# A change to a kernel

A Trainium2 kernel in Tile for eight cores. Each change is traced through the code before it is run; then its result is given, and at the end why.

## The inputs

From the reference program:

~~~python
kernel_name = 'mk_sandwich_d1_jaxref_r8_ff4196'
~~~

The reference program's inputs, by name, type and shape, before any split over the cores:

~~~text
L0_attn_x: bfloat16 [16, 512, 128]
L0_attn_Wq: bfloat16 [128, 128]
L0_attn_Wk: bfloat16 [128, 128]
L0_attn_Wv: bfloat16 [128, 128]
L0_attn_Wo: bfloat16 [128, 128]
L0_attn_W_down_kv: bfloat16 [128, 32]
L0_attn_W_up_k: bfloat16 [32, 128]
L0_attn_W_up_v: bfloat16 [32, 128]
L0_ffn_wq: bfloat16 [128, 128]
L0_ffn_wk: bfloat16 [128, 128]
L0_ffn_wv: bfloat16 [128, 128]
L0_ffn_wo: bfloat16 [128, 128]
L0_ffn_w_router: bfloat16 [128, 8]
L0_ffn_wg: bfloat16 [8, 128, 384]
L0_ffn_wu: bfloat16 [8, 128, 384]
L0_ffn_wd: bfloat16 [8, 384, 128]
L0_ffn_g1: bfloat16 [128]
L0_ffn_g2: bfloat16 [128]
~~~

## The kernel

This version passes the check below.

~~~python
import numpy as np
from concourse import mybir
F32 = mybir.dt.float32
BF16 = mybir.dt.bfloat16
F16 = mybir.dt.float16
ALU = mybir.AluOpType
ACTF = mybir.ActivationFunctionType
AX = mybir.AxisListType
P = "L0_attn_"
Q = "L0_ffn_"
def input_shard_spec():
    return {"L0_attn_x": (("core_a", "core_b", "hbm"), None, None)}
def _tables():
    t = np.arange(512, dtype=np.float64) - 256.0
    ep = np.broadcast_to(np.exp(1e-4 * t), (128, 512))
    em = np.broadcast_to(np.exp(-1e-4 * t), (128, 512))
    k = np.arange(128)[:, None]
    q = np.arange(128)[None, :]
    cfix = np.minimum(1.0, np.exp(-2e-4 * (k - q)))
    p = np.arange(128)
    mask = ((p[:, None] % 32) // 8 == np.arange(4)[None, :]).astype(np.float64)
    ones = (p % 32 == 8).astype(np.float64)[:, None]
    first = np.concatenate([ep, em, cfix, mask, ones], axis=1).astype(np.float32)
    inv = 1.0 / 10000.0 ** (np.arange(0, 8, 2, dtype=np.float32) / 8)
    ang = np.arange(512, dtype=np.float32)[None, :] * inv[p % 4][:, None]
    rope = np.concatenate([np.cos(ang), np.sin(ang)], axis=1).astype(np.float32)
    sel = np.zeros((128, 4, 128), np.float16)
    pat = np.zeros((128, 4, 128), np.float16)
    for i in range(4):
        for j in range(4):
            for d in range(8):
                sel[32 * i + 8 * j + d, j, 32 * i + d] = 1.0
                pat[32 * i + 8 * j + d, j, 32 * i + 8] = -0.35
    half = np.concatenate([np.eye(128, dtype=np.float16), sel.reshape(128, 512), pat.reshape(128, 512)], axis=1)
    return np.ascontiguousarray(first), np.ascontiguousarray(rope), np.ascontiguousarray(half)
def kernel(tc, ins, outs):
    nc = tc.nc
    V, G, A, T = nc.vector, nc.gpsimd, nc.scalar, nc.tensor
    out = outs[0]
    first_np, rope_np, half_np = _tables()
    d_first = nc.inline_tensor(first_np, name="tab_first")
    d_rope = nc.inline_tensor(rope_np, name="tab_rope")
    d_half = nc.inline_tensor(half_np, name="tab_half")
    from contextlib import ExitStack
    with ExitStack() as es:
        cp = es.enter_context(tc.sbuf_pool(name="const", bufs=1))
        wp = es.enter_context(tc.sbuf_pool(name="work", bufs=2))
        pp = es.enter_context(tc.psum_pool(name="psum", bufs=1))
        def ct(shape, dt, name):
            return cp.tile(shape, dt, name=name, tag=name)
        def wt(shape, dt, tag, bufs=2):
            return wp.tile(shape, dt, name=tag, tag=tag, bufs=bufs)
        def ps(tag, shape, dt=F32, bufs=1):
            return pp.tile(shape, dt, name=tag, tag=tag, bufs=bufs)
        xt = ct([128, 8, 128], BF16, "xt")
        xin = ins[P + "x"]
        for b in range(2):
            for h in range(2):
                eng = nc.sync if h == 0 else nc.scalar
                eng.dma_start(
                    out=xt[:, 4 * b + 2 * h : 4 * b + 2 * h + 2, :],
                    in_=xin[b, 256 * h : 256 * h + 256, :].rearrange("(c p) d -> p c d", p=128),
                )
        tab16 = ct([128, 1152], F16, "tab16")
        G.dma_start(out=tab16[:], in_=d_half[:, :])
        ident = tab16[:, 0:128]
        wk = ct([128, 128], BF16, "wk")
        wv = ct([128, 128], BF16, "wv")
        wdn = ct([128, 32], BF16, "wdn")
        wq = ct([128, 128], BF16, "wq")
        wuk = ct([32, 128], BF16, "wuk")
        wuv = ct([32, 128], BF16, "wuv")
        for t, n in ((wk, "Wk"), (wv, "Wv"), (wdn, "W_down_kv"), (wq, "Wq"), (wuk, "W_up_k"), (wuv, "W_up_v")):
            nc.sync.dma_start(out=t[:], in_=ins[P + n][:, :])
        tab32 = ct([128, 1157], F32, "tab32")
        nc.scalar.dma_start(out=tab32[:], in_=d_first[:, :])
        Ep, Em = tab32[:, 0:512], tab32[:, 512:1024]
        cfix = tab32[:, 1024:1152]
        kmask = tab32[:, 1152:1156]
        onesr = tab32[:, 1156:1157]
        wo1 = ct([128, 128], BF16, "wo1")
        wo2 = ct([128, 128], BF16, "wo2")
        for t, n in ((wo1, P + "Wo"), (wo2, Q + "wo")):
            src = ins[n][:, :].rearrange("(i j d) n -> j i d n", i=4, j=4)
            for j in range(4):
                nc.sync.dma_start(out=t[32 * j : 32 * j + 32, :], in_=src[j])
        rope = ct([128, 1024], F32, "rope")
        nc.sync.dma_start(out=rope[:], in_=d_rope[:, :])
        cosT, sinT = rope[:, 0:512], rope[:, 512:1024]
        w2 = {}
        for n in ("wq", "wk", "wv"):
            w2[n] = ct([128, 128], BF16, "w2" + n)
            nc.sync.dma_start(out=w2[n][:], in_=ins[Q + n][:, :])
        gg = ct([128, 2], BF16, "gg")
        nc.sync.dma_start(out=gg[:, 0:1], in_=ins[Q + "g1"][:].rearrange("(p o) -> p o", o=1))
        nc.sync.dma_start(out=gg[:, 1:2], in_=ins[Q + "g2"][:].rearrange("(p o) -> p o", o=1))
        wr = ct([128, 8], BF16, "wr")
        nc.sync.dma_start(out=wr[:], in_=ins[Q + "w_router"][:, :])
        wg = ct([128, 8, 384], BF16, "wg")
        wu = ct([128, 8, 384], BF16, "wu")
        wd = ct([128, 8, 3, 128], BF16, "wd")
        nc.sync.dma_start(out=wg[:], in_=ins[Q + "wg"][:, :, :].rearrange("x d h -> d x h"))
        nc.sync.dma_start(out=wu[:], in_=ins[Q + "wu"][:, :, :].rearrange("x d h -> d x h"))
        for hc in range(3):
            nc.sync.dma_start(
                out=wd[:, :, hc, :], in_=ins[Q + "wd"][:, 128 * hc : 128 * hc + 128, :].rearrange("x p d -> p x d")
            )
        nhalf = ct([128, 8], F32, "nhalf")
        G.memset(nhalf[:], -0.5)
        wuvp = ct([32, 4, 4, 8], BF16, "wuvp")
        G.tensor_copy(out=wuvp[:], in_=wuv[:].rearrange("p (i j d) -> p j i d", i=4, j=4))
        wvp = ct([128, 4, 4, 8], BF16, "wvp")
        G.tensor_copy(out=wvp[:], in_=w2["wv"][:].rearrange("p (i j d) -> p j i d", i=4, j=4))
        rot = {}
        for n in ("wq", "wk"):
            rot[n] = ct([128, 16, 8], BF16, "rot" + n)
            src = w2[n][:].rearrange("p (h e) -> p h e", e=8)
            G.tensor_scalar(rot[n][:, :, 0:4], src[:, :, 4:8], -1.0, None, ALU.mult)
            G.tensor_copy(out=rot[n][:, :, 4:8], in_=src[:, :, 0:4])
        gf = ct([128, 2], F32, "gf")
        G.tensor_copy(out=gf[:], in_=gg[:])
        identb = ct([128, 128], BF16, "identb")
        V.tensor_copy(out=identb[:], in_=ident)
        wkv = ct([128, 128], F16, "wkv")
        wkvT = ct([128, 128], F16, "wkvT")
        V.tensor_tensor(wkv[:], wk[:], wv[:], ALU.add)
        pt = ps("mm", [128, 512], F16, 2)
        T.transpose(pt[:, 0:128], wkv[:], ident)
        V.tensor_copy(out=wkvT[:], in_=pt[:, 0:128])
        acomp = ct([128, 32], F16, "acomp")
        pm = ps("mm", [128, 512], F32, 2)
        T.matmul(pm[:, 0:32], wkvT[:], wdn[:], start=True, stop=True)
        V.tensor_copy(out=acomp[:], in_=pm[:, 0:32])
        recall = ct([128, 2, 2, 64], F32, "recall")
        def ln_stats(mv, srcs, tag):
            for c, s in enumerate(srcs):
                st = wt([128, 6], F32, "st", 4)
                V.bn_stats(st[:], s)
                V.bn_aggr(mv[:, c, :], st[:])
        def power(dst, src, n):
            G.tensor_tensor(dst, src, nhalf[:, 0:n], ALU.pow)
        x1 = ct([128, 8, 128], F32, "x1")
        yv = ct([128, 8, 128], F32, "yv")
        hv = ct([128, 8, 128], F32, "hv")
        res = ct([128, 8, 128], BF16, "res")
        SC1 = 1.0 / (float(np.sqrt(np.float32(128.0))) + 1e-8)
        SC2 = float(8 ** -0.5)
        def transpose_to(dst, src, n, scale=None):
            pt = ps("mm", [128, 512], F16, 2)
            for c in range(n):
                T.transpose(pt[:, 128 * c : 128 * c + 128], src[:, c, :], ident)
            if scale is None:
                V.tensor_copy(out=dst, in_=pt[:, 0 : 128 * n])
            else:
                V.tensor_scalar(dst, pt[:, 0 : 128 * n], scale, None, ALU.mult)
        ynTs = {}
        def layer1(b):
            xb = xt[:, 4 * b : 4 * b + 4, :]
            mv = wt([128, 4, 2], F32, "mv")
            ln_stats(mv, [xb[:, c, :] for c in range(4)], "a")
            ve = wt([128, 4], F32, "ve")
            G.tensor_scalar(ve[:], mv[:, :, 1], 1e-5, None, ALU.add)
            r = wt([128, 4], F32, "r")
            power(r[:], ve[:], 4)
            xn = wt([128, 4, 128], F16, "xn")
            for c in range(4):
                V.tensor_scalar(xn[:, c, :], xb[:, c, :], mv[:, c, 0:1], r[:, c : c + 1], ALU.subtract, ALU.mult)
            xnT = wt([128, 512], F16, "xnT")
            transpose_to(xnT[:], xn, 4)
            pl = ps("mm", [128, 512], F32, 2)
            T.matmul(pl[0:32, :], acomp[:], xnT[:], start=True, stop=True)
            latT = wt([32, 512], F16, "latT")
            V.tensor_copy(out=latT[:], in_=pl[0:32, :])
            pk = ps("mm", [128, 512], F32, 2)
            T.matmul(pk[:], wuk[:], latT[:], start=True, stop=True)
            kk = []
            for s, e in enumerate((Ep, Em)):
                kc = wt([128, 512], F16, "kc")
                V.tensor_tensor(kc[:], pk[:], e, ALU.mult)
                km = wt([128, 4, 512], F16, "km%d" % s)
                for j in range(4):
                    V.tensor_scalar(km[:, j, :], kc[:], kmask[:, j : j + 1], None, ALU.mult)
                kk.append(km)
            pq = ps("mm", [128, 512], F32, 2)
            T.matmul(pq[:], wq[:], xnT[:], start=True, stop=True)
            qq = []
            for s, e in enumerate((Em, Ep)):
                qs = wt([128, 512], F16, "qs%d" % s)
                V.tensor_tensor(qs[:], pq[:], e, ALU.mult)
                qq.append(qs)
            pv_ = ps("mm", [128, 512], F32, 2)
            for c in range(4):
                T.matmul(pv_[:, 128 * c : 128 * c + 128], latT[:, 128 * c : 128 * c + 128], wuvp[:].rearrange("p a b c -> p (a b c)"), start=True, stop=True)
            v1 = wt([128, 4, 16, 9], F16, "v1")
            G.memset(v1[:, :, :, 8:9], 1.0)
            V.tensor_copy(out=v1[:].rearrange("p c s e -> p (c s) e")[:, :, 0:8], in_=pv_[:].rearrange("p (a e) -> p a e", e=8))
            o1 = wt([128, 4, 128], F16, "o")
            for hh in range(2):
                pv = ps("pv", [128, 4, 8, 9], F32, 1)
                started = False
                for jj in range(2):
                    j = 2 * hh + jj
                    for c in range(4):
                        for ip in range(2):
                            sc = ps("sc", [128, 2, 512], F32, 2)
                            for u in range(2):
                                i = 2 * ip + u
                                rows = slice(32 * i, 32 * i + 32)
                                kc_ = slice(128 * c, 128 * c + 128)
                                T.matmul(sc[:, u, 128 * c : 512], kk[0][rows, j, kc_], qq[0][rows, 128 * c : 512], start=True, stop=True)
                                if c:
                                    T.matmul(sc[:, u, 0 : 128 * c], kk[1][rows, j, kc_], qq[1][rows, 0 : 128 * c], start=True, stop=True)
                            dg = sc[:, :, 128 * c : 128 * c + 128]
                            V.tensor_tensor(dg, dg, cfix.unsqueeze(1).to_broadcast([128, 2, 128]), ALU.mult)
                            pr = wt([128, 2, 512], BF16, "pr", 4)
                            A.activation(pr[:], sc[:], ACTF.Exp, scale=SC1)
                            for u in range(2):
                                i = 2 * ip + u
                                for qc in range(4):
                                    T.matmul(
                                        pv[:, qc, jj * 4 + i, :], pr[:, u, 128 * qc : 128 * qc + 128], v1[:, c, j * 4 + i, :],
                                        start=not started, stop=(c == 3), skip_group_check=True,
                                    )
                                    started = True
                rc = recall[:, 0, b, 32 * hh : 32 * hh + 32].rearrange("p (q s) -> p q s", q=4)
                V.reciprocal(rc, pv[:, :, :, 8])
                V.tensor_tensor(
                    o1[:].rearrange("p c (h s e) -> p c h s e", h=2, e=8)[:, :, hh],
                    pv[:, :, :, 0:8], rc.unsqueeze(3).to_broadcast([128, 4, 8, 8]), ALU.mult,
                )
            oT = wt([128, 512], F16, "oT")
            transpose_to(oT[:], o1, 4)
            pa = ps("mm", [128, 512], F32, 2)
            for c in range(4):
                T.matmul(pa[:, 128 * c : 128 * c + 128], oT[:, 128 * c : 128 * c + 128], wo1[:], start=True, stop=True)
            mv = wt([128, 4, 2], F32, "mv")
            ln_stats(mv, [pa[:, 128 * c : 128 * c + 128] for c in range(4)], "b")
            ve = wt([128, 4], F32, "ve")
            G.tensor_scalar(ve[:], mv[:, :, 1], 1e-5, None, ALU.add)
            r = wt([128, 4], F32, "r")
            power(r[:], ve[:], 4)
            t1 = wt([128, 4, 128], F32, "t1")
            for c in range(4):
                V.tensor_scalar(t1[:, c, :], pa[:, 128 * c : 128 * c + 128], mv[:, c, 0:1], r[:, c : c + 1], ALU.subtract, ALU.mult)
            x1b = x1[:, 4 * b : 4 * b + 4, :]
            V.tensor_tensor(x1b, t1[:], xb, ALU.add)
            mv2 = wt([128, 4, 2], F32, "mv2")
            ln_stats(mv2, [x1b[:, c, :] for c in range(4)], "c")
            ve2 = wt([128, 2, 4], F32, "ve2")
            G.tensor_scalar(ve2[:, 0, :], mv2[:, :, 1], 1e-5, None, ALU.add)
            G.tensor_scalar(ve2[:, 1, :], mv2[:, :, 1], 1.0 + 1e-6, 1e-11, ALU.mult, ALU.add)
            r2 = wt([128, 2, 4], F32, "r2")
            power(r2[:].rearrange("p a b -> p (a b)"), ve2[:].rearrange("p a b -> p (a b)"), 8)
            yn = wt([128, 4, 128], F16, "yn")
            for c in range(4):
                V.tensor_scalar(yn[:, c, :], x1b[:, c, :], mv2[:, c, 0:1], r2[:, 1, c : c + 1], ALU.subtract, ALU.mult)
                G.tensor_scalar(yv[:, 4 * b + c, :], x1b[:, c, :], mv2[:, c, 0:1], r2[:, 0, c : c + 1], ALU.subtract, ALU.mult)
            ynT = wt([128, 512], F16, "ynT")
            transpose_to(ynT[:], yn, 4, gf[:, 0:1])
            ynTs[b] = ynT
        hnTs = {}
        def layer2(b):
            ynT = ynTs[b]
            rp = {}
            for n in ("wk", "wq"):
                pa = ps("mm", [128, 512], F32, 2)
                T.matmul(pa[:], w2[n][:], ynT[:], start=True, stop=True)
                ta = wt([128, 512], F32, "ta")
                V.tensor_tensor(ta[:], pa[:], cosT, ALU.mult)
                pb = ps("mm", [128, 512], F32, 2)
                T.matmul(pb[:], rot[n][:].rearrange("p a b -> p (a b)"), ynT[:], start=True, stop=True)
                tb = wt([128, 512], F32, "tb")
                V.tensor_tensor(tb[:], pb[:], sinT, ALU.mult)
                z = wt([128, 512], F16, "rp" + n)
                V.tensor_tensor(z[:], ta[:], tb[:], ALU.add)
                rp[n] = z
            kmx = wt([128, 1], F32, "kmx")
            V.tensor_reduce(kmx[:], rp["wk"][:], AX.X, ALU.max, apply_absolute_value=True)
            mst = wt([128, 512], F16, "mst")
            V.tensor_scalar(mst[:], tab16[:, 640:1152], kmx[:, 0:1], None, ALU.mult)
            qab = wt([128, 512], F16, "qab")
            V.scalar_tensor_tensor(qab[:], rp["wq"][:], -1.0, rp["wq"][:], ALU.mult, ALU.max)
            kx = wt([128, 4, 512], F16, "kx")
            qx = wt([128, 4, 512], F16, "qx")
            for j in range(4):
                sel = tab16[:, 128 + 128 * j : 256 + 128 * j]
                pe_ = ps("mm", [128, 512], F32, 2)
                T.matmul(pe_[:], sel, rp["wk"][:], start=True, stop=True)
                V.tensor_scalar(kx[:, j, :], pe_[:], onesr, None, ALU.add)
                pe_ = ps("mm", [128, 512], F32, 2)
                T.matmul(pe_[:], sel, rp["wq"][:], start=True, stop=False)
                T.matmul(pe_[:], mst[:, 128 * j : 128 * j + 128], qab[:], start=False, stop=True)
                V.tensor_copy(out=qx[:, j, :], in_=pe_[:])
            pv_ = ps("mm", [128, 512], F32, 2)
            for c in range(4):
                T.matmul(pv_[:, 128 * c : 128 * c + 128], ynT[:, 128 * c : 128 * c + 128], wvp[:].rearrange("p a b c -> p (a b c)"), start=True, stop=True)
            v2 = wt([128, 4, 16, 9], F16, "v1")
            G.memset(v2[:, :, :, 8:9], 1.0)
            V.tensor_copy(out=v2[:].rearrange("p c s e -> p (c s) e")[:, :, 0:8], in_=pv_[:].rearrange("p (a e) -> p a e", e=8))
            hnT = wt([128, 512], F16, "hnT")
            hnTs[b] = hnT
            for qh in range(2):
                q0 = 256 * qh
                banks = []
                for c in range(2 * qh + 1):
                    banks.append([(c, 0, 0, 256), (c, 1, 256, 256)])
                    banks.append([(c, 2, 0, 256), (c, 3, 256, 256)])
                cl = 2 * qh + 1
                banks.append([(cl, j, 128 * j, 128) for j in range(4)])
                pv = ps("pv", [128, 2, 16, 9], F32, 1)
                started = False
                for bk in banks:
                    for ip in range(2):
                        sc = ps("sc", [128, 2, 512], F32, 2)
                        for u in range(2):
                            i = 2 * ip + u
                            rows = slice(32 * i, 32 * i + 32)
                            for c, j, off, w in bk:
                                qs = q0 + 256 - w
                                T.matmul(sc[:, u, off : off + w], kx[rows, j, 128 * c : 128 * c + 128], qx[rows, j, qs : qs + w], start=True, stop=True)
                        pr = wt([128, 2, 512], BF16, "pr", 4)
                        A.activation(pr[:], sc[:], ACTF.Exp, scale=SC2)
                        c0, _, _, w0 = bk[0]
                        n = len(bk)
                        if c0 >= 2 * qh:
                            dv = pr[:].rearrange("p u (n w) -> p u n w", n=n)[:, :, :, 0:128]
                            G.affine_select(
                                out=dv, in_=dv, pattern=[[0, 2], [0, n], [1, 128]], compare_op=ALU.is_ge, fill=0.0, base=0, channel_multiplier=-1
                            )
                        for u in range(2):
                            i = 2 * ip + u
                            for c, j, off, w in bk:
                                for qi in range(2):
                                    if qi < 2 - w // 128:
                                        continue
                                    o = off + 128 * (qi - (2 - w // 128))
                                    T.matmul(
                                        pv[:, qi, j * 4 + i, :], pr[:, u, o : o + 128], v2[:, c, j * 4 + i, :],
                                        start=not started, stop=(c == 2 * qh + qi), skip_group_check=True,
                                    )
                                    started = True
                rc = recall[:, 1, b, 32 * qh : 32 * qh + 32].rearrange("p (q s) -> p q s", q=2)
                V.reciprocal(rc, pv[:, :, :, 8])
                o2 = wt([128, 2, 128], F16, "o2")
                V.tensor_tensor(
                    o2[:].rearrange("p c (s e) -> p c s e", e=8),
                    pv[:, :, :, 0:8], rc.unsqueeze(3).to_broadcast([128, 2, 16, 8]), ALU.mult,
                )
                oT = wt([128, 256], F16, "o2T")
                transpose_to(oT[:], o2, 2)
                pa = ps("mm", [128, 512], F32, 2)
                for c in range(2):
                    T.matmul(pa[:, 128 * c : 128 * c + 128], oT[:, 128 * c : 128 * c + 128], wo2[:], start=True, stop=True)
                ch = 4 * b + 2 * qh
                hb = hv[:, ch : ch + 2, :]
                V.tensor_tensor(hb, pa[:, 0:256].rearrange("p (c d) -> p c d", d=128), yv[:, ch : ch + 2, :], ALU.add)
                mv = wt([128, 2, 2], F32, "mvh")
                ln_stats(mv, [hb[:, c, :] for c in range(2)], "d")
                ms = wt([128, 2], F32, "ms")
                V.tensor_tensor(ms[:], mv[:, :, 0], mv[:, :, 0], ALU.mult)
                V.scalar_tensor_tensor(ms[:], ms[:], 1e-6, mv[:, :, 1], ALU.add, ALU.add)
                rr = wt([128, 2], F32, "rr")
                power(rr[:], ms[:], 2)
                hn = wt([128, 2, 128], F16, "hn")
                for c in range(2):
                    V.tensor_scalar(hn[:, c, :], hb[:, c, :], rr[:, c : c + 1], None, ALU.mult)
                transpose_to(hnT[:, q0 : q0 + 256], hn, 2, gf[:, 1:2])
        def moe(b):
            hnT = hnTs[b]
            pl = ps("mm", [128, 512], F32, 2)
            for c in range(4):
                T.matmul(pl[:, 8 * c : 8 * c + 8], hnT[:, 128 * c : 128 * c + 128], wr[:], start=True, stop=True)
            lg = wt([128, 4, 8], F32, "lg")
            V.tensor_copy(out=lg[:], in_=pl[:, 0:32].rearrange("p (c x) -> p c x", x=8))
            m1 = wt([128, 4], F32, "m1")
            V.tensor_reduce(m1[:], lg[:], AX.X, ALU.max)
            m1b = m1[:].unsqueeze(2).to_broadcast([128, 4, 8])
            ld = wt([128, 4, 8], F32, "ld")
            V.tensor_tensor(ld[:], lg[:], m1b, ALU.subtract)
            eq = wt([128, 4, 8], F32, "eq")
            V.tensor_scalar(eq[:], ld[:], 0.0, -1e30, ALU.is_ge, ALU.mult)
            V.tensor_tensor(eq[:], eq[:], ld[:], ALU.add)
            m2 = wt([128, 4], F32, "m2")
            V.tensor_reduce(m2[:], eq[:], AX.X, ALU.max)
            sl = wt([128, 4, 8], F32, "sl")
            V.tensor_tensor(sl[:], ld[:], m2[:].unsqueeze(2).to_broadcast([128, 4, 8]), ALU.is_ge)
            ex = wt([128, 4, 8], F32, "ex")
            A.activation(ex[:], ld[:], ACTF.Exp)
            V.tensor_tensor(ex[:], ex[:], sl[:], ALU.mult)
            sm = wt([128, 4], F32, "sm")
            V.tensor_reduce(sm[:], ex[:], AX.X, ALU.add)
            V.reciprocal(sm[:], sm[:])
            cb = wt([128, 4, 8], F16, "cb")
            V.tensor_tensor(cb[:], ex[:], sm[:].unsqueeze(2).to_broadcast([128, 4, 8]), ALU.mult)
            acc = ps("acc", [128, 4, 128], F32, 1)
            for x in range(8):
                pc = ps("mm", [128, 512], F32, 2)
                for c in range(4):
                    T.matmul(pc[:, 128 * c : 128 * c + 128], cb[:, c, x : x + 1].to_broadcast([128, 128]), ident, start=True, stop=True)
                xs = wt([128, 512], F16, "xs")
                V.tensor_tensor(xs[:], hnT[:], pc[:], ALU.mult)
                for hc in range(3):
                    hs = slice(128 * hc, 128 * hc + 128)
                    gu = ps("sc", [128, 2, 512], F32, 2)
                    T.matmul(gu[:, 0, :], wg[:, x, hs], hnT[:], start=True, stop=True)
                    T.matmul(gu[:, 1, :], wu[:, x, hs], xs[:], start=True, stop=True)
                    sg = wt([128, 512], F16, "sg", 3)
                    A.activation(sg[:], gu[:, 0, :], ACTF.Silu)
                    hh = wt([128, 512], F16, "hh", 3)
                    V.tensor_tensor(hh[:], sg[:], gu[:, 1, :], ALU.mult)
                    for c in range(4):
                        T.matmul(
                            acc[:, c, :], hh[:, 128 * c : 128 * c + 128], wd[:, x, hc, :],
                            start=(x == 0 and hc == 0 and c == 0), stop=(x == 7 and hc == 2), skip_group_check=True,
                        )
            hb = hv[:, 4 * b : 4 * b + 4, :]
            f = wt([128, 4, 128], F32, "f")
            V.tensor_tensor(f[:], acc[:], hb, ALU.add)
            mv = wt([128, 4, 2], F32, "mv")
            ln_stats(mv, [f[:, c, :] for c in range(4)], "e")
            ve = wt([128, 4], F32, "ve")
            G.tensor_scalar(ve[:], mv[:, :, 1], 1e-5, None, ALU.add)
            r = wt([128, 4], F32, "r")
            power(r[:], ve[:], 4)
            for c in range(4):
                V.tensor_scalar(f[:, c, :], f[:, c, :], mv[:, c, 0:1], r[:, c : c + 1], ALU.subtract, ALU.mult)
            V.tensor_tensor(res[:, 4 * b : 4 * b + 4, :], f[:], x1[:, 4 * b : 4 * b + 4, :], ALU.add)
        layer1(0)
        layer1(1)
        layer2(0)
        layer2(1)
        moe(0)
        moe(1)
        every = ct([128, 8, 1024], BF16, "every")
        with tc.collective(replica_groups=[list(range(8))], shared_outs=[every[:]], sems=1) as cc:
            (recv,) = cc.sems
            cc.remote_dma_broadcast_einops(every[:], res[:].rearrange("p c d -> p (c d)"), remote_sem=recv, repeat="R p f -> S p R f")
            cc.wait_inc(recv, 16, acquire=[every[:]])
        ov = out[:, :, :].rearrange("(r b) (c p) d -> p r b c d", b=2, p=128)
        ev = every[:].rearrange("p r (b c d) -> p r b c d", b=2, d=128)
        for r in range(8):
            eng = nc.sync if r % 2 == 0 else nc.scalar
            eng.dma_start(out=ov[:, r].rearrange("p b c d -> p (b c) d") if False else ov[:, r], in_=ev[:, r])
~~~

## The check

Each version is built for the chip and then run in the instruction-level simulator with its race detector on. The run must end, and the outputs must be finite and agree with the reference within bounds. A version can fail by a data race, a semaphore race, a deadlock, NaN or inf, wrong values, a read of memory that it has not written, or a refusal by the build. The simulator fills memory that was never written with NaN and refuses most reads of bytes that still belong to an earlier tile. Tile gives a tile its slot at its first write; tiles of one tag take their slots in the order in which the code first writes them, while other ready work may be reordered; a deadlock over slots is found when the kernel is built.

## Change 1, to the kernel above

~~~diff
--- before.py
+++ after.py
@@ -11,16 +11,13 @@
 def input_shard_spec():
     return {"L0_attn_x": (("core_a", "core_b", "hbm"), None, None)}
 def _tables():
-    t = np.arange(512, dtype=np.float64) - 256.0
-    ep = np.broadcast_to(np.exp(1e-4 * t), (128, 512))
-    em = np.broadcast_to(np.exp(-1e-4 * t), (128, 512))
     k = np.arange(128)[:, None]
     q = np.arange(128)[None, :]
     cfix = np.minimum(1.0, np.exp(-2e-4 * (k - q)))
     p = np.arange(128)
     mask = ((p[:, None] % 32) // 8 == np.arange(4)[None, :]).astype(np.float64)
     ones = (p % 32 == 8).astype(np.float64)[:, None]
-    first = np.concatenate([ep, em, cfix, mask, ones], axis=1).astype(np.float32)
+    first = np.concatenate([cfix, mask, ones], axis=1).astype(np.float32)
     inv = 1.0 / 10000.0 ** (np.arange(0, 8, 2, dtype=np.float32) / 8)
     ang = np.arange(512, dtype=np.float32)[None, :] * inv[p % 4][:, None]
     rope = np.concatenate([np.cos(ang), np.sin(ang)], axis=1).astype(np.float32)
@@ -50,34 +47,56 @@
             return cp.tile(shape, dt, name=name, tag=name)
         def wt(shape, dt, tag, bufs=2):
             return wp.tile(shape, dt, name=tag, tag=tag, bufs=bufs)
-        def ps(tag, shape, dt=F32, bufs=1):
-            return pp.tile(shape, dt, name=tag, tag=tag, bufs=bufs)
+        PSB = {"sc": 2, "dg": 2, "pv": 1, "mm": 1}
+        def ps(tag, shape, dt=F32):
+            return pp.tile(shape, dt, name=tag, tag=tag, bufs=PSB[tag])
+        nhalf = ct([128, 8], F32, "nhalf")
+        G.memset(nhalf[:], -0.5)
+        warm = ct([128, 1], F32, "warm")
+        G.tensor_tensor(warm[:], nhalf[:, 0:1], nhalf[:, 0:1], ALU.mult)
+        G.tensor_tensor(warm[:], warm[:], nhalf[:, 0:1], ALU.pow)
+        tq = ct([128, 512], F32, "tq")
+        G.iota(tq[:], pattern=[[1, 512]], base=-256, channel_multiplier=0, allow_small_or_imprecise_dtypes=True)
+        E_ = ct([128, 1024], F32, "etab")
+        Ep, Em = E_[:, 0:512], E_[:, 512:1024]
+        A.activation(Ep, tq[:], ACTF.Exp, scale=1e-4)
+        A.activation(Em, tq[:], ACTF.Exp, scale=-1e-4)
         xt = ct([128, 8, 128], BF16, "xt")
         xin = ins[P + "x"]
-        for b in range(2):
-            for h in range(2):
-                eng = nc.sync if h == 0 else nc.scalar
-                eng.dma_start(
-                    out=xt[:, 4 * b + 2 * h : 4 * b + 2 * h + 2, :],
-                    in_=xin[b, 256 * h : 256 * h + 256, :].rearrange("(c p) d -> p c d", p=128),
-                )
-        tab16 = ct([128, 1152], F16, "tab16")
-        G.dma_start(out=tab16[:], in_=d_half[:, :])
-        ident = tab16[:, 0:128]
+        def load_x(eng, b, h):
+            eng.dma_start(
+                out=xt[:, 4 * b + 2 * h : 4 * b + 2 * h + 2, :],
+                in_=xin[b, 256 * h : 256 * h + 256, :].rearrange("(c p) d -> p c d", p=128),
+            )
+        tabi = ct([128, 128], F16, "tabi")
+        ident = tabi[:]
+        tab32 = ct([128, 133], F32, "tab32")
+        tab16 = ct([128, 1024], F16, "tab16")
         wk = ct([128, 128], BF16, "wk")
         wv = ct([128, 128], BF16, "wv")
         wdn = ct([128, 32], BF16, "wdn")
         wq = ct([128, 128], BF16, "wq")
         wuk = ct([32, 128], BF16, "wuk")
         wuv = ct([32, 128], BF16, "wuv")
-        for t, n in ((wk, "Wk"), (wv, "Wv"), (wdn, "W_down_kv"), (wq, "Wq"), (wuk, "W_up_k"), (wuv, "W_up_v")):
-            nc.sync.dma_start(out=t[:], in_=ins[P + n][:, :])
-        tab32 = ct([128, 1157], F32, "tab32")
+        load_x(nc.sync, 0, 0)
+        load_x(nc.scalar, 0, 1)
+        nc.sync.dma_start(out=wk[:], in_=ins[P + "Wk"][:, :])
+        nc.scalar.dma_start(out=wv[:], in_=ins[P + "Wv"][:, :])
+        nc.gpsimd.dma_start(out=tabi[:], in_=d_half[:, 0:128])
+        nc.sync.dma_start(out=wdn[:], in_=ins[P + "W_down_kv"][:, :])
+        nc.scalar.dma_start(out=wuk[:], in_=ins[P + "W_up_k"][:, :])
+        nc.sync.dma_start(out=wq[:], in_=ins[P + "Wq"][:, :])
         nc.scalar.dma_start(out=tab32[:], in_=d_first[:, :])
-        Ep, Em = tab32[:, 0:512], tab32[:, 512:1024]
-        cfix = tab32[:, 1024:1152]
-        kmask = tab32[:, 1152:1156]
-        onesr = tab32[:, 1156:1157]
+        nc.sync.dma_start(out=wuv[:], in_=ins[P + "W_up_v"][:, :])
+        cfix = tab32[:, 0:128]
+        kmask = tab32[:, 128:132]
+        onesr = tab32[:, 132:133]
+        load_x(nc.sync, 1, 0)
+        load_x(nc.sync, 1, 1)
+        w2 = {}
+        for n in ("wq", "wk", "wv"):
+            w2[n] = ct([128, 128], BF16, "w2" + n)
+            nc.sync.dma_start(out=w2[n][:], in_=ins[Q + n][:, :])
         wo1 = ct([128, 128], BF16, "wo1")
         wo2 = ct([128, 128], BF16, "wo2")
         for t, n in ((wo1, P + "Wo"), (wo2, Q + "wo")):
@@ -87,10 +106,7 @@
         rope = ct([128, 1024], F32, "rope")
         nc.sync.dma_start(out=rope[:], in_=d_rope[:, :])
         cosT, sinT = rope[:, 0:512], rope[:, 512:1024]
-        w2 = {}
-        for n in ("wq", "wk", "wv"):
-            w2[n] = ct([128, 128], BF16, "w2" + n)
-            nc.sync.dma_start(out=w2[n][:], in_=ins[Q + n][:, :])
+        nc.sync.dma_start(out=tab16[:], in_=d_half[:, 128:1152])
         gg = ct([128, 2], BF16, "gg")
         nc.sync.dma_start(out=gg[:, 0:1], in_=ins[Q + "g1"][:].rearrange("(p o) -> p o", o=1))
         nc.sync.dma_start(out=gg[:, 1:2], in_=ins[Q + "g2"][:].rearrange("(p o) -> p o", o=1))
@@ -105,32 +121,34 @@
             nc.sync.dma_start(
                 out=wd[:, :, hc, :], in_=ins[Q + "wd"][:, 128 * hc : 128 * hc + 128, :].rearrange("x p d -> p x d")
             )
-        nhalf = ct([128, 8], F32, "nhalf")
-        G.memset(nhalf[:], -0.5)
         wuvp = ct([32, 4, 4, 8], BF16, "wuvp")
-        G.tensor_copy(out=wuvp[:], in_=wuv[:].rearrange("p (i j d) -> p j i d", i=4, j=4))
         wvp = ct([128, 4, 4, 8], BF16, "wvp")
-        G.tensor_copy(out=wvp[:], in_=w2["wv"][:].rearrange("p (i j d) -> p j i d", i=4, j=4))
         rot = {}
-        for n in ("wq", "wk"):
-            rot[n] = ct([128, 16, 8], BF16, "rot" + n)
-            src = w2[n][:].rearrange("p (h e) -> p h e", e=8)
-            G.tensor_scalar(rot[n][:, :, 0:4], src[:, :, 4:8], -1.0, None, ALU.mult)
-            G.tensor_copy(out=rot[n][:, :, 4:8], in_=src[:, :, 0:4])
         gf = ct([128, 2], F32, "gf")
-        G.tensor_copy(out=gf[:], in_=gg[:])
-        identb = ct([128, 128], BF16, "identb")
-        V.tensor_copy(out=identb[:], in_=ident)
-        wkv = ct([128, 128], F16, "wkv")
-        wkvT = ct([128, 128], F16, "wkvT")
-        V.tensor_tensor(wkv[:], wk[:], wv[:], ALU.add)
-        pt = ps("mm", [128, 512], F16, 2)
-        T.transpose(pt[:, 0:128], wkv[:], ident)
-        V.tensor_copy(out=wkvT[:], in_=pt[:, 0:128])
         acomp = ct([128, 32], F16, "acomp")
-        pm = ps("mm", [128, 512], F32, 2)
-        T.matmul(pm[:, 0:32], wkvT[:], wdn[:], start=True, stop=True)
-        V.tensor_copy(out=acomp[:], in_=pm[:, 0:32])
+        v1s = {}
+        for b in range(2):
+            v1s[b] = ct([128, 4, 16, 9], F16, "v1%d" % b)
+            G.memset(v1s[b][:, :, :, 8:9], 1.0)
+        def prep_first():
+            wkv = ct([128, 128], F16, "wkv")
+            wkvT = ct([128, 128], F16, "wkvT")
+            V.tensor_tensor(wkv[:], wk[:], wv[:], ALU.add)
+            pt = ps("mm", [128, 512], F16)
+            T.transpose(pt[:, 0:128], wkv[:], ident)
+            A.copy(wkvT[:], pt[:, 0:128])
+            pm = ps("dg", [128, 512], F32)
+            T.matmul(pm[:, 0:32], wkvT[:], wdn[:], start=True, stop=True)
+            A.copy(acomp[:], pm[:, 0:32])
+            G.tensor_copy(out=wuvp[:], in_=wuv[:].rearrange("p (i j d) -> p j i d", i=4, j=4))
+        def prep_second():
+            G.tensor_copy(out=wvp[:], in_=w2["wv"][:].rearrange("p (i j d) -> p j i d", i=4, j=4))
+            for n in ("wq", "wk"):
+                rot[n] = ct([128, 16, 8], BF16, "rot" + n)
+                src = w2[n][:].rearrange("p (h e) -> p h e", e=8)
+                G.tensor_scalar(rot[n][:, :, 0:4], src[:, :, 4:8], -1.0, None, ALU.mult)
+                G.tensor_copy(out=rot[n][:, :, 4:8], in_=src[:, :, 0:4])
+            G.tensor_copy(out=gf[:], in_=gg[:])
         recall = ct([128, 2, 2, 64], F32, "recall")
         def ln_stats(mv, srcs, tag):
             for c, s in enumerate(srcs):
@@ -145,92 +163,127 @@
         res = ct([128, 8, 128], BF16, "res")
         SC1 = 1.0 / (float(np.sqrt(np.float32(128.0))) + 1e-8)
         SC2 = float(8 ** -0.5)
-        def transpose_to(dst, src, n, scale=None):
-            pt = ps("mm", [128, 512], F16, 2)
+        def transpose_to(dst, src, n, scale=None, tag="mm", act=False):
+            pt = ps(tag, [128, 512], F16)
             for c in range(n):
                 T.transpose(pt[:, 128 * c : 128 * c + 128], src[:, c, :], ident)
-            if scale is None:
+            if act:
+                A.activation(dst, pt[:, 0 : 128 * n], ACTF.Copy, scale=1.0 if scale is None else scale)
+            elif scale is None:
                 V.tensor_copy(out=dst, in_=pt[:, 0 : 128 * n])
             else:
                 V.tensor_scalar(dst, pt[:, 0 : 128 * n], scale, None, ALU.mult)
         ynTs = {}
-        def layer1(b):
+        L1 = {}
+        def pre1(b):
+            first = b == 0
             xb = xt[:, 4 * b : 4 * b + 4, :]
             mv = wt([128, 4, 2], F32, "mv")
             ln_stats(mv, [xb[:, c, :] for c in range(4)], "a")
             ve = wt([128, 4], F32, "ve")
-            G.tensor_scalar(ve[:], mv[:, :, 1], 1e-5, None, ALU.add)
+            V.tensor_scalar(ve[:], mv[:, :, 1], 1e-5, None, ALU.add)
             r = wt([128, 4], F32, "r")
             power(r[:], ve[:], 4)
             xn = wt([128, 4, 128], F16, "xn")
             for c in range(4):
-                V.tensor_scalar(xn[:, c, :], xb[:, c, :], mv[:, c, 0:1], r[:, c : c + 1], ALU.subtract, ALU.mult)
+                eng = V if first else G
+                eng.tensor_scalar(xn[:, c, :], xb[:, c, :], mv[:, c, 0:1], r[:, c : c + 1], ALU.subtract, ALU.mult)
+            if first:
+                prep_first()
             xnT = wt([128, 512], F16, "xnT")
-            transpose_to(xnT[:], xn, 4)
-            pl = ps("mm", [128, 512], F32, 2)
+            transpose_to(xnT[:], xn, 4, tag="mm")
+            pl = ps("sc" if first else "mm", [128, 512], F32)
             T.matmul(pl[0:32, :], acomp[:], xnT[:], start=True, stop=True)
             latT = wt([32, 512], F16, "latT")
-            V.tensor_copy(out=latT[:], in_=pl[0:32, :])
-            pk = ps("mm", [128, 512], F32, 2)
+            if first:
+                A.copy(latT[:], pl[0:32, :])
+            else:
+                V.tensor_copy(out=latT[:], in_=pl[0:32, :])
+            qq = [wt([128, 512], F16, "qs0"), wt([128, 512], F16, "qs1")]
+            kms = [wt([128, 4, 512], F16, "km0"), wt([128, 4, 512], F16, "km1")]
+            pq = ps("sc" if first else "mm", [128, 512], F32)
+            T.matmul(pq[:], wq[:], xnT[:], start=True, stop=True)
+            V.tensor_tensor(qq[0][:], pq[:], Em, ALU.mult)
+            pk = ps("dg" if first else "mm", [128, 512], F32)
             T.matmul(pk[:], wuk[:], latT[:], start=True, stop=True)
-            kk = []
-            for s, e in enumerate((Ep, Em)):
-                kc = wt([128, 512], F16, "kc")
-                V.tensor_tensor(kc[:], pk[:], e, ALU.mult)
-                km = wt([128, 4, 512], F16, "km%d" % s)
-                for j in range(4):
-                    V.tensor_scalar(km[:, j, :], kc[:], kmask[:, j : j + 1], None, ALU.mult)
-                kk.append(km)
-            pq = ps("mm", [128, 512], F32, 2)
-            T.matmul(pq[:], wq[:], xnT[:], start=True, stop=True)
-            qq = []
-            for s, e in enumerate((Em, Ep)):
-                qs = wt([128, 512], F16, "qs%d" % s)
-                V.tensor_tensor(qs[:], pq[:], e, ALU.mult)
-                qq.append(qs)
-            pv_ = ps("mm", [128, 512], F32, 2)
+            kc0 = wt([128, 512], F16, "kc0")
+            V.tensor_tensor(kc0[:], pk[:], Ep, ALU.mult)
+            kc1 = wt([128, 512], F16, "kc1")
+            meng = V if first else G
+            meng.tensor_scalar(kms[0][:, 0, :], kc0[:], kmask[:, 0:1], None, ALU.mult)
+            V.tensor_tensor(kc1[:], pk[:], Em, ALU.mult)
+            meng.tensor_scalar(kms[1][:, 0, :], kc1[:], kmask[:, 0:1], None, ALU.mult)
+            V.tensor_tensor(qq[1][:], pq[:], Ep, ALU.mult)
+            pv_ = ps("mm", [128, 512], F32)
             for c in range(4):
                 T.matmul(pv_[:, 128 * c : 128 * c + 128], latT[:, 128 * c : 128 * c + 128], wuvp[:].rearrange("p a b c -> p (a b c)"), start=True, stop=True)
-            v1 = wt([128, 4, 16, 9], F16, "v1")
-            G.memset(v1[:, :, :, 8:9], 1.0)
+            v1 = v1s[b]
             V.tensor_copy(out=v1[:].rearrange("p c s e -> p (c s) e")[:, :, 0:8], in_=pv_[:].rearrange("p (a e) -> p a e", e=8))
+            for j in range(1, 4):
+                for s, kc in ((0, kc0), (1, kc1)):
+                    G.tensor_scalar(kms[s][:, j, :], kc[:], kmask[:, j : j + 1], None, ALU.mult)
             o1 = wt([128, 4, 128], F16, "o")
-            for hh in range(2):
-                pv = ps("pv", [128, 4, 8, 9], F32, 1)
-                started = False
-                for jj in range(2):
-                    j = 2 * hh + jj
-                    for c in range(4):
-                        for ip in range(2):
-                            sc = ps("sc", [128, 2, 512], F32, 2)
-                            for u in range(2):
-                                i = 2 * ip + u
-                                rows = slice(32 * i, 32 * i + 32)
-                                kc_ = slice(128 * c, 128 * c + 128)
-                                T.matmul(sc[:, u, 128 * c : 512], kk[0][rows, j, kc_], qq[0][rows, 128 * c : 512], start=True, stop=True)
-                                if c:
-                                    T.matmul(sc[:, u, 0 : 128 * c], kk[1][rows, j, kc_], qq[1][rows, 0 : 128 * c], start=True, stop=True)
-                            dg = sc[:, :, 128 * c : 128 * c + 128]
-                            V.tensor_tensor(dg, dg, cfix.unsqueeze(1).to_broadcast([128, 2, 128]), ALU.mult)
-                            pr = wt([128, 2, 512], BF16, "pr", 4)
-                            A.activation(pr[:], sc[:], ACTF.Exp, scale=SC1)
-                            for u in range(2):
-                                i = 2 * ip + u
-                                for qc in range(4):
-                                    T.matmul(
-                                        pv[:, qc, jj * 4 + i, :], pr[:, u, 128 * qc : 128 * qc + 128], v1[:, c, j * 4 + i, :],
-                                        start=not started, stop=(c == 3), skip_group_check=True,
-                                    )
-                                    started = True
+            L1[b] = dict(kk=kms, qq=qq, v1=v1, o1=o1)
+        OFF = [[(0, 128, 384), (1, 0, 128)], [(1, 256, 256), (2, 0, 256)], [(2, 384, 128), (3, 0, 384)]]
+        def attn1(b, j):
+            d = L1[b]
+            kk, qq, v1, o1 = d["kk"], d["qq"], d["v1"], d["o1"]
+            hh, jj = j // 2, j % 2
+            if jj == 0:
+                d["pv"] = ps("pv", [128, 4, 8, 9], F32)
+                d["n"] = 0
+            pv = d["pv"]
+            def pvmm(src, qc, c, i):
+                T.matmul(pv[:, qc, jj * 4 + i, :], src, v1[:, c, j * 4 + i, :], start=(d["n"] == 0), stop=(d["n"] >= 96), skip_group_check=True)
+                d["n"] += 1
+            dgs = wt([128, 4, 512], F32, "dgs", 2)
+            for i in range(4):
+                rows = slice(32 * i, 32 * i + 32)
+                dg = ps("dg", [128, 512], F32)
+                for c in range(4):
+                    cs = slice(128 * c, 128 * c + 128)
+                    T.matmul(dg[:, cs], kk[0][rows, j, cs], qq[0][rows, cs], start=True, stop=True)
+                V.tensor_tensor(
+                    dgs[:, i, :].rearrange("p (c q) -> p c q", q=128), dg[:].rearrange("p (c q) -> p c q", q=128),
+                    cfix.unsqueeze(1).to_broadcast([128, 4, 128]), ALU.mult,
+                )
+            for bk in range(3):
+                for ip in range(2):
+                    sc = ps("sc", [128, 2, 512], F32)
+                    for u in range(2):
+                        i = 2 * ip + u
+                        rows = slice(32 * i, 32 * i + 32)
+                        off = 0
+                        for c, qs, w in OFF[bk]:
+                            s = 0 if qs > 128 * c else 1
+                            T.matmul(sc[:, u, off : off + w], kk[s][rows, j, 128 * c : 128 * c + 128], qq[s][rows, qs : qs + w], start=True, stop=True)
+                            off += w
+                    pr = wt([128, 2, 512], BF16, "pr", 4)
+                    A.activation(pr[:], sc[:], ACTF.Exp, scale=SC1)
+                    for u in range(2):
+                        off = 0
+                        for c, qs, w in OFF[bk]:
+                            for k in range(w // 128):
+                                pvmm(pr[:, u, off : off + 128], qs // 128 + k, c, 2 * ip + u)
+                                off += 128
+            prd = wt([128, 4, 512], BF16, "prd", 2)
+            A.activation(prd[:], dgs[:], ACTF.Exp, scale=SC1)
+            for i in range(4):
+                for c in range(4):
+                    pvmm(prd[:, i, 128 * c : 128 * c + 128], c, c, i)
+            if jj == 1:
                 rc = recall[:, 0, b, 32 * hh : 32 * hh + 32].rearrange("p (q s) -> p q s", q=4)
                 V.reciprocal(rc, pv[:, :, :, 8])
                 V.tensor_tensor(
                     o1[:].rearrange("p c (h s e) -> p c h s e", h=2, e=8)[:, :, hh],
                     pv[:, :, :, 0:8], rc.unsqueeze(3).to_broadcast([128, 4, 8, 8]), ALU.mult,
                 )
+        def post1(b):
+            xb = xt[:, 4 * b : 4 * b + 4, :]
+            o1 = L1[b]["o1"]
             oT = wt([128, 512], F16, "oT")
             transpose_to(oT[:], o1, 4)
-            pa = ps("mm", [128, 512], F32, 2)
+            pa = ps("mm", [128, 512], F32)
             for c in range(4):
                 T.matmul(pa[:, 128 * c : 128 * c + 128], oT[:, 128 * c : 128 * c + 128], wo1[:], start=True, stop=True)
             mv = wt([128, 4, 2], F32, "mv")
@@ -259,15 +312,16 @@
             transpose_to(ynT[:], yn, 4, gf[:, 0:1])
             ynTs[b] = ynT
         hnTs = {}
-        def layer2(b):
+        L2 = {}
+        def pre2(b):
             ynT = ynTs[b]
             rp = {}
             for n in ("wk", "wq"):
-                pa = ps("mm", [128, 512], F32, 2)
+                pa = ps("mm", [128, 512], F32)
                 T.matmul(pa[:], w2[n][:], ynT[:], start=True, stop=True)
                 ta = wt([128, 512], F32, "ta")
                 V.tensor_tensor(ta[:], pa[:], cosT, ALU.mult)
-                pb = ps("mm", [128, 512], F32, 2)
+                pb = ps("mm", [128, 512], F32)
                 T.matmul(pb[:], rot[n][:].rearrange("p a b -> p (a b)"), ynT[:], start=True, stop=True)
                 tb = wt([128, 512], F32, "tb")
                 V.tensor_tensor(tb[:], pb[:], sinT, ALU.mult)
@@ -277,29 +331,32 @@
             kmx = wt([128, 1], F32, "kmx")
             V.tensor_reduce(kmx[:], rp["wk"][:], AX.X, ALU.max, apply_absolute_value=True)
             mst = wt([128, 512], F16, "mst")
-            V.tensor_scalar(mst[:], tab16[:, 640:1152], kmx[:, 0:1], None, ALU.mult)
+            V.tensor_scalar(mst[:], tab16[:, 512:1024], kmx[:, 0:1], None, ALU.mult)
             qab = wt([128, 512], F16, "qab")
             V.scalar_tensor_tensor(qab[:], rp["wq"][:], -1.0, rp["wq"][:], ALU.mult, ALU.max)
             kx = wt([128, 4, 512], F16, "kx")
             qx = wt([128, 4, 512], F16, "qx")
             for j in range(4):
                 sel = tab16[:, 128 + 128 * j : 256 + 128 * j]
-                pe_ = ps("mm", [128, 512], F32, 2)
+                pe_ = ps("mm", [128, 512], F32)
                 T.matmul(pe_[:], sel, rp["wk"][:], start=True, stop=True)
                 V.tensor_scalar(kx[:, j, :], pe_[:], onesr, None, ALU.add)
-                pe_ = ps("mm", [128, 512], F32, 2)
+                pe_ = ps("mm", [128, 512], F32)
                 T.matmul(pe_[:], sel, rp["wq"][:], start=True, stop=False)
                 T.matmul(pe_[:], mst[:, 128 * j : 128 * j + 128], qab[:], start=False, stop=True)
                 V.tensor_copy(out=qx[:, j, :], in_=pe_[:])
-            pv_ = ps("mm", [128, 512], F32, 2)
+            pv_ = ps("mm", [128, 512], F32)
             for c in range(4):
                 T.matmul(pv_[:, 128 * c : 128 * c + 128], ynT[:, 128 * c : 128 * c + 128], wvp[:].rearrange("p a b c -> p (a b c)"), start=True, stop=True)
-            v2 = wt([128, 4, 16, 9], F16, "v1")
+            v2 = wt([128, 4, 16, 9], F16, "v2")
             G.memset(v2[:, :, :, 8:9], 1.0)
             V.tensor_copy(out=v2[:].rearrange("p c s e -> p (c s) e")[:, :, 0:8], in_=pv_[:].rearrange("p (a e) -> p a e", e=8))
-            hnT = wt([128, 512], F16, "hnT")
-            hnTs[b] = hnT
-            for qh in range(2):
+            hnTs[b] = wt([128, 512], F16, "hnT")
+            L2[b] = dict(kx=kx, qx=qx, v2=v2)
+        def attn2(b, qh):
+            kx, qx, v2 = L2[b]["kx"], L2[b]["qx"], L2[b]["v2"]
+            hnT = hnTs[b]
+            if True:
                 q0 = 256 * qh
                 banks = []
                 for c in range(2 * qh + 1):
@@ -307,11 +364,11 @@
                     banks.append([(c, 2, 0, 256), (c, 3, 256, 256)])
                 cl = 2 * qh + 1
                 banks.append([(cl, j, 128 * j, 128) for j in range(4)])
-                pv = ps("pv", [128, 2, 16, 9], F32, 1)
+                pv = ps("pv", [128, 2, 16, 9], F32)
                 started = False
                 for bk in banks:
                     for ip in range(2):
-                        sc = ps("sc", [128, 2, 512], F32, 2)
+                        sc = ps("sc", [128, 2, 512], F32)
                         for u in range(2):
                             i = 2 * ip + u
                             rows = slice(32 * i, 32 * i + 32)
@@ -348,7 +405,7 @@
                 )
                 oT = wt([128, 256], F16, "o2T")
                 transpose_to(oT[:], o2, 2)
-                pa = ps("mm", [128, 512], F32, 2)
+                pa = ps("mm", [128, 512], F32)
                 for c in range(2):
                     T.matmul(pa[:, 128 * c : 128 * c + 128], oT[:, 128 * c : 128 * c + 128], wo2[:], start=True, stop=True)
                 ch = 4 * b + 2 * qh
@@ -367,7 +424,7 @@
                 transpose_to(hnT[:, q0 : q0 + 256], hn, 2, gf[:, 1:2])
         def moe(b):
             hnT = hnTs[b]
-            pl = ps("mm", [128, 512], F32, 2)
+            pl = ps("mm", [128, 512], F32)
             for c in range(4):
                 T.matmul(pl[:, 8 * c : 8 * c + 8], hnT[:, 128 * c : 128 * c + 128], wr[:], start=True, stop=True)
             lg = wt([128, 4, 8], F32, "lg")
@@ -392,16 +449,16 @@
             V.reciprocal(sm[:], sm[:])
             cb = wt([128, 4, 8], F16, "cb")
             V.tensor_tensor(cb[:], ex[:], sm[:].unsqueeze(2).to_broadcast([128, 4, 8]), ALU.mult)
-            acc = ps("acc", [128, 4, 128], F32, 1)
+            acc = ps("pv", [128, 4, 128], F32)
             for x in range(8):
-                pc = ps("mm", [128, 512], F32, 2)
+                pc = ps("mm", [128, 512], F32)
                 for c in range(4):
                     T.matmul(pc[:, 128 * c : 128 * c + 128], cb[:, c, x : x + 1].to_broadcast([128, 128]), ident, start=True, stop=True)
                 xs = wt([128, 512], F16, "xs")
                 V.tensor_tensor(xs[:], hnT[:], pc[:], ALU.mult)
                 for hc in range(3):
                     hs = slice(128 * hc, 128 * hc + 128)
-                    gu = ps("sc", [128, 2, 512], F32, 2)
+                    gu = ps("sc", [128, 2, 512], F32)
                     T.matmul(gu[:, 0, :], wg[:, x, hs], hnT[:], start=True, stop=True)
                     T.matmul(gu[:, 1, :], wu[:, x, hs], xs[:], start=True, stop=True)
                     sg = wt([128, 512], F16, "sg", 3)
@@ -425,10 +482,23 @@
             for c in range(4):
                 V.tensor_scalar(f[:, c, :], f[:, c, :], mv[:, c, 0:1], r[:, c : c + 1], ALU.subtract, ALU.mult)
             V.tensor_tensor(res[:, 4 * b : 4 * b + 4, :], f[:], x1[:, 4 * b : 4 * b + 4, :], ALU.add)
-        layer1(0)
-        layer1(1)
-        layer2(0)
-        layer2(1)
+        pre1(0)
+        attn1(0, 0)
+        pre1(1)
+        prep_second()
+        for j in range(1, 4):
+            attn1(0, j)
+        attn1(1, 0)
+        post1(0)
+        pre2(0)
+        for j in range(1, 4):
+            attn1(1, j)
+        attn2(0, 0)
+        post1(1)
+        pre2(1)
+        attn2(0, 1)
+        attn2(1, 0)
+        attn2(1, 1)
         moe(0)
         moe(1)
         every = ct([128, 8, 1024], BF16, "every")
~~~

### Trace

1. The hunks in order.
- `_tables`: `ep`/`em` leave `first`, which becomes 128+4+1 = 133 columns; `half` keeps ident 0:128, sel 128:640, pat 640:1152.
- `PSB`: fixed bufs for `sc`, `dg`, `pv`, `mm`; `nhalf` moves up; `warm`, `tq` and `etab` are built on chip.
- Loads: `tabi` takes `d_half[:, 0:128]`, `tab16` shrinks to 1024 columns from `d_half[:, 128:1152]`, and the queues are rearranged.
- Weight preparation: `prep_first`, `prep_second`, constant tiles `v1s`.
- `transpose_to` gains `tag` and `act`.
- `layer1` becomes `pre1`, `attn1` and `post1`, with `dg`, `dgs` and `prd`.
- `layer2` becomes `pre2` and `attn2`; `mst` reads `tab16[:, 512:1024]`.
- `moe`: `acc` uses tag `pv`.
- The calls are interleaved.

2. PSUM space. `sc` is [128,2,512] F32, two banks, times 2 = 4. `dg` takes 2, `pv` 1 and `mm` 1. The total is 8 banks, exactly what the chip has. `acc` is 2048 bytes, one bank, so sharing `pv` fits. SBUF growth is mainly `dgs` 16 KiB, `prd` 8 KiB and `etab` 4 KiB, while `tab32` shrinks by 4 KiB. No limit is passed.

3. Exponent tables. `G.iota(tq[:], pattern=[[1, 512]], base=-256, ...)` gives -256..255, as the old `t` did. `A.activation(Ep, tq[:], ACTF.Exp, scale=1e-4)` writes `etab[:, 0:512]` and the next line the other half, so each byte has a writer before `pre1` reads it. ScalarE's Exp error is in ulps and small here. `cfix`, `kmask` and `onesr` at 0:128, 128:132 and 132:133 match the new concatenation.

4. Does `mm` with one buffer deadlock in `pre1(1)`? There `pq` and `pk` are both `mm`. `pk`'s matmul needs `pq` released, and `pq` is last read by `V.tensor_tensor(qq[1][:], pq[:], Ep, ALU.mult)`, which stands after the reads of `pk`. That instruction needs only `pq` and `Ep`, and writes `qs1`, whose second slot is free. It does not depend on `kc0` or `kc1`, and ready work may be moved ahead of the blocked VectorE reads. So the slot can be freed and there is no dependence cycle. For b = 0, `pq` is in `sc` and `pk` in `dg`, so the question does not arise.

5. `pv` slot across the interleave. `attn1(1, 0)` opens `pv` for b=1; `post1(0)` and `pre2(0)` use only `mm`; `attn1(1, 1)` closes it with the reciprocal. `attn1(0, 2)`/`(0, 3)` open and close theirs before that. `attn2` and `moe` open theirs later, each read before the next first write. No holder waits on a later `pv`.

6. The accumulation count. Each `OFF` bank covers 512 columns, four 128-blocks, so a bank contributes 4 x 4 heads = 16 matmuls; three banks give 48, and the diagonal 16, so 64 per `j` and 128 per `pv`. `start=(d["n"] == 0)` fires once. That matches the Trainium skill's PSUM idiom: `first_mm` only on the first matmul in the bank, after which columns with clear bits overwrite and then add.

7. `OFF` coverage. Key chunk 0 meets queries 128:512, chunk 1 meets 0:128 and 256:512, chunk 2 meets 0:256 and 384:512, chunk 3 meets 0:384. With the diagonal from `dg`, all 16 blocks appear once. `s = 0 if qs > 128 * c else 1` picks `kk[0]` for (0,128), and `kk[1]` for (1,0), as before. The diagonal uses `kk[0]`, `qq[0]` and `cfix`, also as before. GpSimd takes only SBUF operands in the added work, `kc`, `kmask`, `xb`, `mv` and `r` among them.

8. Preparation order. `prep_first()` runs before `acomp` is read; `prep_second()` before `post1(0)` reads `gf` and `pre2(0)` reads `rot` and `wvp`. `v1s` ones are set by memset and columns 0:8 by the copy. `identb` is dropped and has no remaining reader.

9. The table slices in `pre2`. The tile is now filled by `nc.sync.dma_start(out=tab16[:], in_=d_half[:, 128:1152])`. Its columns 0:512 hold `sel`, and 512:1024 hold `pat`. The `mst` line moved to `tab16[:, 512:1024]`, correct. Did the `sel` line move too? It still reads `sel = tab16[:, 128 + 128 * j : 256 + 128 * j]`, an unchanged context line.
- j=0 reads 128:256, which is `sel` for j=1.
- j=1 reads 256:384, `sel` for j=2.
- j=2 reads 384:512, `sel` for j=3.
- j=3 reads 512:640, which is `pat` for j=0.
All four are in bounds and written, so nothing is refused.

10. Following that. `kx[:, 0, :]` holds head group 1's keys and `qx[:, 0, :]` its queries, yet the P·V matmul takes `v2[:, c, j * 4 + i, :]` with j=0, and `mst` adds group 0's shift. Groups 0 to 2 therefore weight their own values by a neighbour's scores. For j=3, `kx` row 32i+8 is 1 - 0.35 times a sum of keys and the other rows are zero, so these scores are unrelated to the reference. No later line undoes this permutation: `wo2` and `wvp` keep the (j, i) layout. `o2` is wrong in every head for nearly all positions, and goes through `hv`, the router and the experts into `res`.

11. Could it overflow instead? The shift is no longer matched to its head, and j=3 multiplies two linear sums. With an exponent scale of 8^-0.5, weights of ordinary size leave Exp finite; large weights could give inf. The input scale is not printed, so this stays a smaller possibility.

12. Weighing. Slots, banks, counts and order close in steps 2 to 8. The stale `sel` offset is certain on every schedule, and is legal to build and run. The expected failure is finite but wrong output from layer 2's attention, with inf as the lesser alternative.

Verdict before the run: it gives wrong values (chance of passing: 3 in 100).

### Result

The version produced NaN or inf.

~~~text
concourse.bass_interp.WorkerFailure: Worker process crashed during simulation: 1 (exit code 1), 2 (exit code 1), 3 (exit code 1), 4 (exit code 1), 5 (exit code 1), 6 (exit code 1), 7 (exit code 1), 8 (exit code 1)
Worker 1 raised bass_rust.NonfiniteError: dt.float32@sc_1565_set:[[1024, 128], [1, 1024]]_acted has 1022 nonfinite elements, 0.77972412109375%
(The other workers' errors are in this exception's `raised`, and on stderr.)
~~~

## Trying a fix

Steps 9 and 10 found the stale `sel` slice, step 11 the overflow. The message's `[[1024, 128], [1, 1024]]` fits a whole `sc`; 1022 of 131072 elements is 0.7797%. Likely `attn2`'s Exp overflowed on unrelated scores and mismatched shifts. `sel` must start at column 0; `mst` already moved.

~~~diff
--- before.py
+++ after.py
@@ -338,5 +338,5 @@
             qx = wt([128, 4, 512], F16, "qx")
             for j in range(4):
-                sel = tab16[:, 128 + 128 * j : 256 + 128 * j]
+                sel = tab16[:, 128 * j : 128 + 128 * j]
                 pe_ = ps("mm", [128, 512], F32)
                 T.matmul(pe_[:], sel, rp["wk"][:], start=True, stop=True)
~~~

The four slices become 0:128, 128:256, 256:384 and 384:512, exactly the selection matrices, so each head group again meets its own shift and values. No tile, byte or instruction is added. The remaining risk is a second fault in `moe` or the final collective, which the stopped run may not have reached, or a wrong value in layer 1 that stayed finite. The block coverage and the shared `pv` slot recount correctly, so passing is likely. Chance of passing: 90 in 100.

The patched version passed the check.

The pass confirms that the re-based `sel` slice removes the nonfinite elements and that the rest of the change meets the bounds; the patched version was not run on a chip. It does not show whether the nonfinite elements came from j=3 or from a neighbour's shift, so that Exp overflowed stays likely. The patch cures the fault, adds no order and gives up no part of the change. No other slice of `tab16` needs mending.

## Why change 1 failed

The rule that decides how the fault shows is in the code: `mst` adds -0.35 times a bound on |q·k|, and that shift must belong to the heads whose scores it lowers. For j = 0..2 it met a neighbour's scores.

For j=3, row 32i+8 of `kx` is 1 - 0.35·Σk of group 0, and that factor multiplies the shift. Where it is negative, the negative shift becomes a positive term of the score. Of the 1024-wide activations of an `sc` tile, only the one in `attn2` has operands that depend on the repaired line.

Before the change `tab16` held `ident` in columns 0:128, so an offset of 128 reached the selectors.

On a chip the harm is real (not run): the printed indices pair scores with the wrong heads' values, finite or not, so this is not merely the checker objecting.

The trace in hindsight. Steps 9 and 10 reach the cause; step 11 misjudged how it shows: "so this stays a smaller possibility". Step 12 carried that into the forecast of finite values. Step 11 assumed that ordinary weights keep Exp finite without the matched shift.

The code gave reason to doubt this. `kmx`, `qab`, `pat` and `mst` exist only to lower each head's score by a multiple of its own bound, and `attn2` subtracts no maximum elsewhere. Step 11 says that j=3 "multiplies two linear sums", but omits that one of them contains the shift -0.35·Σ kmx|q| and that the other can change its sign. The size of the overflow still depends on inputs that are not printed.

The counts in steps 2, 6 and 7 recount correctly: 8 banks, 64 matmuls per j, 16 blocks. The patched version changes none of them.

To carry over. When a packed table is split and reloaded from a later column, re-base every slice of it, unchanged lines included. If a stale slice breaks the pairing of a softmax shift with its scores, weigh Exp overflow before settling on finite wrong values.
